# Mixture key projections: split of the rounded-part evacuation between ScalarE and VectorE, second-pair duplication from the SP queue, and a reordered prologue

A Trainium2 kernel in raw Bass, reviewed for correctness before it was run.

## The reference

~~~python
import numpy as np
import jax
import jax.numpy as jnp
def _softmax(x, axis=-1):
    return jax.nn.softmax(x, axis=axis)
def _gelu(x):
    return jax.nn.gelu(x, approximate=True)
def _silu(x):
    return jax.nn.silu(x)
def _sigmoid(x):
    return jax.nn.sigmoid(x)
def _layernorm(x, axis=-1, eps=1e-05):
    m = jnp.mean(x, axis=axis, keepdims=True)
    v = jnp.var(x, axis=axis, keepdims=True)
    return (x - m) / jnp.sqrt(v + eps)
def _scatter_add(tgt, idx, src, axis=0):
    return tgt.at[idx].add(src)
def _segment_sum(src, seg, n):
    return jax.ops.segment_sum(src, seg, n)
kernel_name = 'mk_xattn_ffn_d1_seqx_r2_7f987c'
def setup_inputs(seed: int=0):
    np.random.seed(seed)
    _w = jnp.asarray
    def _rec_inputs():
        import jax
        import jax.numpy as jnp
        _rk = jax.random.key(seed)
        x = 7.22e-05 + 1 * jax.random.normal(jax.random.fold_in(_rk, 1), (8, 512, 512), jnp.float32)
        _lenS = 512 - jax.random.randint(jax.random.fold_in(_rk, 7), (8,), 0, max(1, 512 // 4) + 1, jnp.int32)
        _lenS2 = 77 - jax.random.randint(jax.random.fold_in(_rk, 8), (8,), 0, max(1, 77 // 4) + 1, jnp.int32)
        _ctx_1024P = jax.random.normal(jax.random.fold_in(_rk, 11), (8, 16, 512), jnp.float32)
        _ctx_1024c = jax.random.dirichlet(jax.random.fold_in(_rk, 511), 0.3 * jnp.ones((16,), jnp.float32), (8, 77))
        _ctx_1024t = jnp.einsum('bsk,bkd->bsd', _ctx_1024c, _ctx_1024P)
        _ctx_1024t = _ctx_1024t * jax.lax.rsqrt(jnp.mean(jnp.square(_ctx_1024t)) + 1e-12) * 0.953939
        ctx_1024 = 4.13588e-05 + 0.999923 * (_ctx_1024t + 0.3 * jax.random.normal(jax.random.fold_in(_rk, 611), (8, 77, 512), jnp.float32))
        return (x, ctx_1024, _lenS2)
    x, ctx_1024, _lenS2 = _rec_inputs()
    def _L0_xattn_setup():
        import jax, jax.numpy as jnp
        import numpy as np
        B, N, D, H = (4, 1024, 512, 16)
        DH = D // H
        key = jax.random.key(seed)
        ks = jax.random.split(key, 8)
        scale = 1.0 / np.sqrt(D)
        return {'Q': jax.random.normal(ks[0], (B, N, D), dtype=jnp.float32), 'K': jax.random.normal(ks[1], (B, N, D), dtype=jnp.float32), 'V': jax.random.normal(ks[2], (B, N, D), dtype=jnp.float32), 'valid_lens': jax.random.randint(ks[3], (B,), 1, N, dtype=jnp.int32), 'Wq': jax.random.normal(ks[4], (D, D), dtype=jnp.float32) * scale, 'Wk': jax.random.normal(ks[5], (D, D), dtype=jnp.float32) * scale, 'Wv': jax.random.normal(ks[6], (D, D), dtype=jnp.float32) * scale, 'Wo': jax.random.normal(ks[7], (D, D), dtype=jnp.float32) * scale}
    _L0_xattn_all = _L0_xattn_setup()
    _L0_xattn_in = {k: v for k, v in _L0_xattn_all.items() if k in ('Wq', 'Wk', 'Wv', 'Wo')}
    del _L0_xattn_all
    def _L0_ffn_setup():
        import jax, jax.numpy as jnp
        import numpy as np
        E, TOPK, R = (8, 2, 16)
        D, H, GH = (512, 16, 128)
        HD = D // H
        SCALE = HD ** (-0.5)
        def _svd_moe(x, Wm, U, S, V, b, idx, gates):
            main = jnp.einsum('bsd,od->bso', x, Wm)
            Ug, Sg, Vg = (U[idx], S[idx], V[idx])
            xv = jnp.einsum('bsd,bkrd->bksr', x, Vg)
            xvs = xv * Sg[:, :, None, :]
            eo = jnp.einsum('bksr,bkor->bkso', xvs, Ug)
            expert = jnp.einsum('bkso,bk->bso', eo, gates)
            return main + expert + b
        key = jax.random.key(seed)
        ks = jax.random.split(key, 32)
        B, S = (32, 257)
        inp = {'hidden_states': jax.random.normal(ks[0], (B, S, D), jnp.float32)}
        inp['gw1'] = jax.random.normal(ks[1], (GH, D), jnp.float32) * 0.02
        inp['gb1'] = jnp.zeros((GH,), jnp.float32)
        inp['gw2'] = jax.random.normal(ks[2], (E, GH), jnp.float32) * 0.02
        inp['gb2'] = jnp.zeros((E,), jnp.float32)
        i = 3
        for p in ('q', 'k', 'v', 'o'):
            inp[p + 'Wm'] = jax.random.normal(ks[i], (D, D), jnp.float32) * 0.02
            i += 1
            inp[p + 'U'] = jax.random.normal(ks[i], (E, D, R), jnp.float32) * 0.02
            i += 1
            inp[p + 'S'] = jax.random.normal(ks[i], (E, R), jnp.float32) * 0.1
            i += 1
            inp[p + 'V'] = jax.random.normal(ks[i], (E, R, D), jnp.float32) * 0.02
            i += 1
            inp[p + 'b'] = jnp.zeros((D,), jnp.float32)
        return inp
    _L0_ffn_all = _L0_ffn_setup()
    _L0_ffn_in = {k: v for k, v in _L0_ffn_all.items() if k in ('gw1', 'gb1', 'gw2', 'gb2', 'qWm', 'qU', 'qS', 'qV', 'qb', 'kWm', 'kU', 'kS', 'kV', 'kb', 'vWm', 'vU', 'vS', 'vV', 'vb', 'oWm', 'oU', 'oS', 'oV', 'ob')}
    del _L0_ffn_all
    return {'x': x, 'ctx_1024': ctx_1024, '_lenS2': _lenS2, 'L0_xattn_Wq': _L0_xattn_in['Wq'], 'L0_xattn_Wk': _L0_xattn_in['Wk'], 'L0_xattn_Wv': _L0_xattn_in['Wv'], 'L0_xattn_Wo': _L0_xattn_in['Wo'], 'L0_ffn_gw1': _L0_ffn_in['gw1'], 'L0_ffn_gb1': _L0_ffn_in['gb1'], 'L0_ffn_gw2': _L0_ffn_in['gw2'], 'L0_ffn_gb2': _L0_ffn_in['gb2'], 'L0_ffn_qWm': _L0_ffn_in['qWm'], 'L0_ffn_qU': _L0_ffn_in['qU'], 'L0_ffn_qS': _L0_ffn_in['qS'], 'L0_ffn_qV': _L0_ffn_in['qV'], 'L0_ffn_qb': _L0_ffn_in['qb'], 'L0_ffn_kWm': _L0_ffn_in['kWm'], 'L0_ffn_kU': _L0_ffn_in['kU'], 'L0_ffn_kS': _L0_ffn_in['kS'], 'L0_ffn_kV': _L0_ffn_in['kV'], 'L0_ffn_kb': _L0_ffn_in['kb'], 'L0_ffn_vWm': _L0_ffn_in['vWm'], 'L0_ffn_vU': _L0_ffn_in['vU'], 'L0_ffn_vS': _L0_ffn_in['vS'], 'L0_ffn_vV': _L0_ffn_in['vV'], 'L0_ffn_vb': _L0_ffn_in['vb'], 'L0_ffn_oWm': _L0_ffn_in['oWm'], 'L0_ffn_oU': _L0_ffn_in['oU'], 'L0_ffn_oS': _L0_ffn_in['oS'], 'L0_ffn_oV': _L0_ffn_in['oV'], 'L0_ffn_ob': _L0_ffn_in['ob']}
def reference(x, ctx_1024, _lenS2, L0_xattn_Wq, L0_xattn_Wk, L0_xattn_Wv, L0_xattn_Wo, L0_ffn_gw1, L0_ffn_gb1, L0_ffn_gw2, L0_ffn_gb2, L0_ffn_qWm, L0_ffn_qU, L0_ffn_qS, L0_ffn_qV, L0_ffn_qb, L0_ffn_kWm, L0_ffn_kU, L0_ffn_kS, L0_ffn_kV, L0_ffn_kb, L0_ffn_vWm, L0_ffn_vU, L0_ffn_vS, L0_ffn_vV, L0_ffn_vb, L0_ffn_oWm, L0_ffn_oU, L0_ffn_oS, L0_ffn_oV, L0_ffn_ob):
    import jax
    import jax.numpy as jnp
    def _L0_xattn_ref(Q, K, V, valid_lens, Wq, Wk, Wv, Wo):
        import jax, jax.numpy as jnp
        import numpy as np
        B, N, D, H = (4, 1024, 512, 16)
        DH = D // H
        b, nq, d = Q.shape
        nk = K.shape[1]
        dh = d // H
        q = (Q @ Wq).reshape(b, nq, H, dh).transpose(0, 2, 1, 3)
        k = (K @ Wk).reshape(b, nk, H, dh).transpose(0, 2, 1, 3)
        v = (V @ Wv).reshape(b, nk, H, dh).transpose(0, 2, 1, 3)
        S = jnp.einsum('bhqd,bhkd->bhqk', q, k) / jnp.sqrt(jnp.asarray(dh, (S_dtype := q.dtype)))
        key_pos = jnp.arange(nk)
        mask = key_pos[None, :] < valid_lens[:, None]
        S = jnp.where(mask[:, None, None, :], S, jnp.asarray(-1e+20, S.dtype))
        A = jax.nn.softmax(S, axis=-1)
        O = jnp.einsum('bhqk,bhkd->bhqd', A, v)
        O = O.transpose(0, 2, 1, 3).reshape(b, nq, d)
        return O @ Wo
    def _L0_ffn_ref(hidden_states, gw1, gb1, gw2, gb2, qWm, qU, qS, qV, qb, kWm, kU, kS, kV, kb, vWm, vU, vS, vV, vb, oWm, oU, oS, oV, ob):
        import jax, jax.numpy as jnp
        import numpy as np
        E, TOPK, R = (8, 2, 16)
        D, H, GH = (512, 16, 128)
        HD = D // H
        SCALE = HD ** (-0.5)
        def _svd_moe(x, Wm, U, S, V, b, idx, gates):
            main = jnp.einsum('bsd,od->bso', x, Wm)
            Ug, Sg, Vg = (U[idx], S[idx], V[idx])
            xv = jnp.einsum('bsd,bkrd->bksr', x, Vg)
            xvs = xv * Sg[:, :, None, :]
            eo = jnp.einsum('bksr,bkor->bkso', xvs, Ug)
            expert = jnp.einsum('bkso,bk->bso', eo, gates)
            return main + expert + b
        B, S, _ = hidden_states.shape
        pooled = hidden_states.mean(axis=1)
        h = jax.nn.relu(pooled @ gw1.T + gb1)
        logits = h @ gw2.T + gb2
        top_vals, top_idx = jax.lax.top_k(logits, TOPK)
        gates = jax.nn.softmax(top_vals, axis=-1)
        q = _svd_moe(hidden_states, qWm, qU, qS, qV, qb, top_idx, gates) * SCALE
        k = _svd_moe(hidden_states, kWm, kU, kS, kV, kb, top_idx, gates)
        v = _svd_moe(hidden_states, vWm, vU, vS, vV, vb, top_idx, gates)
        def shp(t):
            return t.reshape(B, S, H, HD).transpose(0, 2, 1, 3)
        q, k, v = (shp(q), shp(k), shp(v))
        attn = jax.nn.softmax(jnp.einsum('bhsd,bhtd->bhst', q, k), axis=-1)
        ctx = jnp.einsum('bhst,bhtd->bhsd', attn, v)
        ctx = ctx.transpose(0, 2, 1, 3).reshape(B, S, D)
        out = _svd_moe(ctx, oWm, oU, oS, oV, ob, top_idx, gates)
        return out
    x = x + _L0_xattn_ref(_layernorm(x, axis=-1), ctx_1024, ctx_1024, _lenS2, L0_xattn_Wq, L0_xattn_Wk, L0_xattn_Wv, L0_xattn_Wo)
    x = x + _L0_ffn_ref(_layernorm(x, axis=-1), L0_ffn_gw1, L0_ffn_gb1, L0_ffn_gw2, L0_ffn_gb2, L0_ffn_qWm, L0_ffn_qU, L0_ffn_qS, L0_ffn_qV, L0_ffn_qb, L0_ffn_kWm, L0_ffn_kU, L0_ffn_kS, L0_ffn_kV, L0_ffn_kb, L0_ffn_vWm, L0_ffn_vU, L0_ffn_vS, L0_ffn_vV, L0_ffn_vb, L0_ffn_oWm, L0_ffn_oU, L0_ffn_oS, L0_ffn_oV, L0_ffn_ob)
    return x
_drawn_inputs = setup_inputs
def setup_inputs(seed=0):
    import zlib
    import numpy as np
    out = dict(_drawn_inputs(seed))
    spreads = {'L0_ffn_gb1': (0.0, 0.8),
     'L0_ffn_gb2': (0.0, 0.8),
     'L0_ffn_qb': (0.0, 0.8),
     'L0_ffn_kb': (0.0, 0.8),
     'L0_ffn_vb': (0.0, 0.1),
     'L0_ffn_ob': (0.0, 0.1)}
    factors = {'L0_ffn_gw1': 8.0,
     'L0_ffn_gw2': 8.0,
     'L0_ffn_qWm': 8.0,
     'L0_ffn_qU': 8.0,
     'L0_ffn_qS': 8.0,
     'L0_ffn_qV': 8.0,
     'L0_ffn_kWm': 8.0,
     'L0_ffn_kU': 8.0,
     'L0_ffn_kS': 8.0,
     'L0_ffn_kV': 8.0,
     'L0_ffn_vU': 8.0,
     'L0_ffn_vS': 8.0,
     'L0_ffn_vV': 8.0,
     'L0_ffn_oU': 8.0,
     'L0_ffn_oS': 8.0,
     'L0_ffn_oV': 8.0}
    for name, (base, spread) in spreads.items():
        noise = np.random.default_rng([zlib.crc32(name.encode()), seed]).standard_normal(out[name].shape)
        drawn = base * np.exp(spread * noise) if base else spread * noise
        out[name] = jnp.asarray(drawn.astype(out[name].dtype))
    for name, factor in factors.items():
        out[name] = (out[name] * factor).astype(out[name].dtype)
    return out
~~~

## The kernel before

This version passed the check below.

Parts that the change does not touch are left out, as marked.

~~~python
from contextlib import ExitStack
import concourse.bass as bass
from concourse import mybir
ALU = mybir.AluOpType
ACT = mybir.ActivationFunctionType
AX = mybir.AxisListType
F32 = mybir.dt.float32
F32R = mybir.dt.float32r
I32 = mybir.dt.int32
U32 = mybir.dt.uint32
P = 128
B, S, D = 8, 512, 512
H, DH = 16, 32
NK = 77
NKP = NK + 1
E, R = 8, 16
DC = D // P
TT = S // P
HJ = H // DC
SCALE = float(DH) ** -0.5
MASKED = -1e20 * float(DH) ** 0.5
EPS = 1e-5
MASK_ROW, SHIFT_ROW = 3 * DH, 3 * DH + 1
ROWS = SHIFT_ROW + 2
QP, KP, VP, OP = range(4)
CROSS, MIX = 0, 1
# ... lines 27 to 30 left out
LATE = 3
PLACES = {MIX: (0, 1, 2, 3, 3), CROSS: (0, 0, 1, 2, 4)}
def mix_cycle(job, tiles, q, k):
    return [("attend", MIX, job, tiles), *q, ("finish", MIX, job), *k]
def mix_then_mix(job):
    tiles = score_tiles(MIX)
    return mix_cycle(job, (MIX, job + 1, 0, tiles - LATE),
                     [("proj", MIX, job + 2, 0, None, (MIX, job + 1, tiles - LATE, tiles)),
                      ("shift", MIX, job + 1), ("lo", MIX, job + 2, 0)],
                     project(MIX, job + 2, 1, (MIX, job + 1)))
def project(half, job, w, early=None, tiles=None):
    return [("proj", half, job, w, early, tiles), ("lo", half, job, w)]
def cross_cycles(fill2, fill3):
    steps = []
    for job in (0, 1):
        proj, lo = project(CROSS, job + 2, 0, (CROSS, job), all_tiles(CROSS, job + 1))
        steps += [proj, ("shift", CROSS, job + 1), lo, ("finish", CROSS, job)]
    return steps + [*fill2, ("scores", all_tiles(CROSS, 3)), ("shift", CROSS, 3), ("finish", CROSS, 2),
                    *fill3, ("finish", CROSS, 3)]
MIX_START = [("weff", QP, None), ("weff", KP, None), ("weff", VP, None), ("proj", MIX, 0, 0, None, None),
             ("proj", MIX, 0, 1, None, None), ("lo", MIX, 0, 0), ("lo", MIX, 0, 1), ("load",), ("keys1",),
             ("vproj", all_tiles(MIX, 0)), ("shift", MIX, 0), ("proj", MIX, 1, 0, None, None), ("ln1",),
             ("lo", MIX, 1, 0), *project(MIX, 1, 1, (MIX, 0)), *mix_then_mix(0), *mix_then_mix(1)]
SECOND_HALF = [("out1",), ("ln2",), ("out2", 1, None), ("xpose",), ("pooled",), ("out2", 2, None),
               ("gate_hidden",), ("gate_top",), ("out2", 3, None), ("residual",)]
PROLOGUE = ([("load",), ("context_keys",), ("ln1", "on VectorE"), ("keys1",), ("context_values",), ("xpose",), *project(CROSS, 0, 0),
             *project(CROSS, 1, 0), ("scores", all_tiles(CROSS, 0)), ("shift", CROSS, 0)]
            + cross_cycles([("first", (CROSS, 2))], [("first", (CROSS, 3))])
            + [step for step in SECOND_HALF if step[0] != "out2"])
BODY = (MIX_START
        + mix_cycle(2, all_tiles(MIX, 3), [("shift", MIX, 3), ("xpose",)],
                    project(CROSS, 0, 0, (MIX, 3)))
        + mix_cycle(3, all_tiles(CROSS, 0), [("shift", CROSS, 0), *project(CROSS, 1, 0)], [])
        + cross_cycles([("weff", OP, (CROSS, 2))], [("out2", 0, (CROSS, 3))])
        + SECOND_HALF)
EPILOGUE = ([step for step in MIX_START if step[0] not in ("load", "keys1", "ln1")]
            + mix_cycle(2, all_tiles(MIX, 3), [("shift", MIX, 3)], [("weff", OP, (MIX, 3))])
            + mix_cycle(3, None, [], []) + [("out2", t, None) for t in range(TT)])
CTX_TILES = [(at, min(at + P, B * NK)) for at in range(0, B * NK, P)]
BANK_USES = {"context_keys": "D" * (2 * DC), "context_values": "D" * len(CTX_TILES),
             "xpose": "A" * TT, "weff": "D" * DC, "vproj": "D" * TT,
             "out1": "D" * TT, "out2": "D", "gate_hidden": "A", "gate_top": "D", "proj": "L"}
def scores_within(step):
    return step[-1] if step[0] in ("scores", "vproj", "attend", "proj") else None
# ... lines 75 to 78 left out
def increments(step):
    name, uses = step[0], bank_uses(step)
    n = {"bank_full": len(uses), "act_evacuated": uses.count("A"), "dve_evacuated": uses.count("D"),
         "lo_evacuated": uses.count("L")}
    if name == "load":
        n |= {"x_loaded": 16, "v1_loaded": 16}
    if name == "context_values":
        n |= {"v1_kept": 16 * len(CTX_TILES)}
    if name == "keys1":
        n |= {"keys1_hi": 1, "keys1_lo": 1, "keys1_stacked": 1 + 3 * HJ}
    if name == "ln1":
        n |= {"pool_settled": int(step == ("ln1",))}
    if name in ("ln1", "ln2"):
        n |= {"ln_step": TT + 1 + TT * (name == "ln1"), "rstd_ready": 1, "xhat_ready": TT}
    if name == "out1":
        n |= {"ln_step": TT}
    if name == "proj":
        slot = step[2] % 2
        n |= {"hi_done": HJ, "lo_step": HJ - 1}
        n |= {f"q_dup{slot}": 16} if step[3] == 0 else {f"k_dup{slot}_01": 16, f"k_dup{slot}_23": 16}
    if scores_within(step):
        tiles = scores_within(step)[3] - scores_within(step)[2]
        n |= {"scores_full": tiles, "rowmax_done": tiles}
    if early_within(step):
        n |= {"scoresT_full": HJ, "exp_done": HJ}
    if name == "shift":
        n |= {"shift_turned": 1, "shift_hi": 1, "shift_lo": 1, "shift_moved": 32}
    if name == "attend":
        n |= {"scoresT_full": HJ * (TT - 1), "exp_done": HJ * (TT - 1), "pv_done": TT - 1,
              "presummed": HJ * (TT - 2)}
    if name == "finish":
        n |= {"pv_done": 1, "copied": 2, "sum_inverted": pieces(step[2]), "normed": pieces(step[2])}
    if name == "weff":
        n |= {f"wm_loaded{dc}": 16 for dc in range(DC)} | {"vs_ready": int(step[1] != OP)}
    if name == "gate_top":
        n |= {"vs_ready": 1, "gate_step": 11, "gate_exp": 1}
    if name == "gate_hidden":
        n |= {"gate_step": 1}
    if name == "pooled":
# ... lines 118 to 145 left out
class Banks:
# ... lines 147 to 149 left out
    def next(self, engine, at, used):
# ... lines 151 to 159 left out
        self.n += 1
        return (self.n - 1) % 2, waits
def no_uses():
    return {"A": 0, "D": 0, "L": 0}
# ... lines 164 to 166 left out
def cross_and_mixture_attention(nc, x, ctxT, lens, Wq1, Wk1, Wv1, Wo1, gw1T, gb1, gw2T, gb2,
                                WmT, U, V, SV, qkb, vb, ob, ident, keypos, expert, rowcoef, out, v1_kept_hbm):
    ctx = ExitStack()
    with ctx:
        def sb(name, shape, dt=F32):
            return ctx.enter_context(nc.sbuf_tensor(name, shape, dt))
        def sem(name):
            return ctx.enter_context(nc.semaphore(name))
# ... lines 175 to 195 left out
        XT = sb("XT", [P, DC, S])
# ... lines 197 to 238 left out
        def bank(name, n):
            return ctx.enter_context(nc.psum_tensor(name, [P, n, 512], F32))
# ... lines 241 to 251 left out
        mask_step = sem("mask_step")
        def walk(engine, loop, handlers):
            pro, each = totals(PROLOGUE), totals(BODY)
            def segment(steps, count, before):
# ... lines 256 to 261 left out
                        banks.n += len(bank_uses(step))
                    count.advance(step)
            c = Count({})
            c.row, c.ahead = None, 0
            segment(PROLOGUE, c, "")
            with loop(0, B - 1) as b:
                c = Count(pro, each, b)
                c.row, c.ahead = b, b + 1
                segment(BODY, c, "**")
            c = Count({k: pro.get(k, 0) + (B - 1) * each.get(k, 0) for k in {**pro, **each}})
            c.row, c.ahead = B - 1, None
            segment(EPILOGUE, c, "**")
        def rows(start, n):
            return slice(start, start + n) if isinstance(start, int) else bass.ds(start, n)
        def normalize(engine):
            for t in range(TT):
                engine.tensor_scalar(xhat[:, t, :], x1[:, t, :], meanvar[:, t, 0:1], rstd[:, t:t + 1],
                                     ALU.subtract, ALU.mult).then_inc(sems["xhat_ready"], 1)
        block = ctx.enter_context(nc.Block())
        @block.sync
        def _(sp):
            for dst, src in ((ctxT_sb, ctxT.rearrange("(c p) n -> p c n", p=P)),
                             (Wk1_sb, Wk1.rearrange("(c p) n -> p c n", p=P))):
                sp.dma_start(dst, src).then_inc(context_loaded, 16)
            for dst, src in ((keypos_sb[:], keypos), (lens_i[:], lens.rearrange("(a n) -> a n", a=1)
                                                      .to_broadcast([P, B])),
                             (rowcoef_sb[:], rowcoef), (ident_sb[:], ident)):
                sp.dma_start(dst, src).then_inc(consts_loaded, 16)
            sp.dma_start(Wv1_sb[:], Wv1.rearrange("(c p) n -> p c n", p=P)).then_inc(context_loaded, 16)
            def load(c, step, banks):
                if c.row is not None:
                    sp.wait_ge(sems["residual_kept"], c.at("residual_kept"))
                    sp.wait_ge(sems["pv_done"], c.at("pv_done"))
                sp.dma_start(x1[:], x[rows(c.ahead, 1)].rearrange("a (t p) d -> p (a t) d", p=P))\
                  .then_inc(sems["x_loaded"], 16)
                if c.row is not None:
                    sp.dma_start(V1[0:NK, :], v1_kept_hbm[rows(c.ahead * NK, NK), :])\
                      .then_inc(sems["v1_loaded"], 16)
            def context_keys(c, step, banks):
                for dst, src in ((Wq1_sb[:], Wq1.rearrange("(c p) n -> p c n", p=P)),
                                 (Wo1_sb[:], Wo1.rearrange("(c p) n -> p c n", p=P)),
# ... lines 303 to 309 left out
                                 (expert_sb[:], expert)):
                    sp.dma_start(dst, src).then_inc(weights_loaded, 16)
                for dc in range(DC):
                    sp.dma_start(wm_ring[:, dc, :], WmT[QP, dc * P:(dc + 1) * P, :])\
                      .then_inc(sems[f"wm_loaded{dc}"], 16)
            def context_values(c, step, banks):
                for n, (first, end) in enumerate(CTX_TILES):
                    sp.wait_ge(sems["dve_evacuated"], c.at("dve_evacuated", n + 1))
                    sp.dma_start(v1_kept_hbm[first:end, :], V2[0:end - first, n % TT, :])\
                      .then_inc(sems["v1_kept"], 16)
                sp.wait_ge(sems["v1_kept"], 16 * len(CTX_TILES))
                sp.dma_start(V1[0:NK, :], v1_kept_hbm[0:NK, :]).then_inc(sems["v1_loaded"], 16)
            def weff(c, step, banks):
                nxt = (step[1] + 1) % 4
                if step[1] == OP and c.ahead is None:
                    return
                for dc in range(DC):
                    sp.wait_ge(sems["dve_evacuated"], c.at("dve_evacuated", dc + 1))
                    sp.dma_start(wm_ring[:, dc, :], WmT[nxt, dc * P:(dc + 1) * P, :])\
                      .then_inc(sems[f"wm_loaded{dc}"], 16)
            def move_shift(c, step, banks):
                for part in range(2):
                    done = ("shift_hi", "shift_lo")[part]
                    sp.wait_ge(sems[done], c.at(done, 1))
                    row = SHIFT_ROW + part
                    sp.dma_start(qs[row:row + 1, step[2] % 2, :, :].rearrange("p j (t n) -> p (j t) n", n=P)
                                 .bitcast(F32), shift[:, part, :].bitcast(F32))\
                      .then_inc(sems["shift_moved"], 16)
            def out2(c, step, banks):
                t = step[1]
                sp.wait_ge(sems["dve_evacuated"], c.at("dve_evacuated", 1))
                sp.dma_start(out[rows(c.row, 1), t * P:(t + 1) * P, :].rearrange("a p d -> p (a d)"),
                             kept[:, t, :]).then_inc(sems["out_stored"], 16)
            walk(sp, sp.Fori, {"load": load, "context_keys": context_keys, "context_values": context_values, "weff": weff, "shift": move_shift,
                               "out2": out2})
            sp.wait_ge(sems["out_stored"], 16 * B * TT)
        @block.gpsimd
        def _(pool):
            for n, (what, value) in enumerate((
                    (ones[:], 1.0), (minus_half[:], -0.5), (negmax[:], 0.0),
                    (qs[MASK_ROW:MASK_ROW + 1, :, :, :].bitcast(F32), 1.0),
                    (ks[MASK_ROW:ROWS, :, :, :].bitcast(F32), 1.0),
                    (ks[MASK_ROW:MASK_ROW + 1, :, :, :].bitcast(F32), 0.0))):
                nc.gpsimd.memset(what, value).then_inc(consts_made, 1)
                pool.wait_ge(consts_made, n + 1)
            def inverse_deviation(c, step, banks):
                pool.wait_ge(sems["ln_step"], c.at("ln_step", TT + 1 + TT * (step[0] == "ln1")))
                if c.row is not None or step[0] == "ln2":
                    pool.wait_ge(sems["xhat_ready"], c.at("xhat_ready"))
                nc.gpsimd.tensor_tensor(rstd[:], vareps[:], minus_half[:], ALU.pow)\
                    .then_inc(sems["rstd_ready"], 1)
                if step[0] == "ln1" and c.row is not None:
                    pool.wait_ge(sems["bank_full"], c.at("bank_full"))
                    pool.wait_ge(sems["rstd_ready"], c.at("rstd_ready", 1))
                    if c.some("pool_settled"):
                        pool.wait_ge(sems["pool_settled"], c.at("pool_settled"))
                    nc.gpsimd.tensor_tensor(pool_carrier[:], minus_half[:, 0:1], minus_half[:, 0:1],
                                            ALU.add).then_inc(sems["pool_settled"], 1)
                    normalize(nc.gpsimd)
            def residual(c, step, banks):
# ... lines 370 to 386 left out
            def presum(c, step, banks):
                for kt in range(1, TT - 1):
                    for j in range(HJ):
# ... lines 390 to 397 left out
                        nc.gpsimd.tensor_tensor(early_sum[:, j, :], first, probs[:, kt % 2 * HJ + j, :],
                                                ALU.add).then_inc(sems["presummed"], 1)
            walk(pool, pool.Fori, {"attend": presum, "finish": divide, "ln1": inverse_deviation, "ln2": inverse_deviation,
                                   "residual": residual})
        @block.scalar
        def _(act):
            def xpose(c, step, banks):
                for t in range(TT):
                    p, _ = banks.next("A", c.at, no_uses())
                    act.wait_ge(sems["bank_full"], c.at("bank_full", t + 1))
                    nc.scalar.activation(XT[:, :, t * P:(t + 1) * P],
                                         pj[:, p, :].rearrange("p (c n) -> p c n", c=DC),
                                         ACT.Copy).then_inc(sems["act_evacuated"], 1)
            def keys1_stack(c, step, banks):
                if c.row is None:
                    act.wait_ge(sems["dve_evacuated"], c.at("dve_evacuated"))
                    act.wait_ge(mask_step, B + 2)
                else:
                    act.wait_ge(sems["pv_done"], c.at("pv_done"))
                nc.scalar.activation(k1_hi[:], K1T[:, :, rows(c.ahead * NK, NK)], ACT.Copy)\
                    .then_inc(sems["keys1_hi"], 1)
                nc.scalar.activation(keys1[MASK_ROW:ROWS, :, :, :].rearrange("p c j k -> p (c j) k"),
                                     mask_rows[MASK_ROW:ROWS, rows(c.ahead, 1), :]
                                     .to_broadcast([ROWS - MASK_ROW, H, NKP]), ACT.Copy)\
                    .then_inc(sems["keys1_stacked"], 1)
                act.wait_ge(sems["keys1_hi"], c.at("keys1_hi", 1))
                for part in (0, 2, 1):
                    if part == 1:
                        act.wait_ge(sems["keys1_lo"], c.at("keys1_lo", 1))
                    for j in range(HJ):
                        src = (k1_lo if part == 1 else k1_hi)[j * DH:(j + 1) * DH]
                        nc.scalar.activation(keys1[part * DH:(part + 1) * DH, :, j, 0:NK], src.bitcast(F32),
                                             ACT.Copy).then_inc(sems["keys1_stacked"], 1)
            def exponentials(c, half, job, kt, done):
                keys = P if half == MIX else NK
                side = (kt if half == MIX else job) % 2
                read = kt - 1
                if c.some("pv_done", read):
                    act.wait_ge(sems["pv_done"], c.at("pv_done", read))
                if kt == 0 and c.some("presummed"):
                    act.wait_ge(sems["presummed"], c.at("presummed"))
                for j in range(HJ):
                    if kt >= 2:
                        act.wait_ge(sems["presummed"], c.at("presummed", HJ * (kt - 2) + j + 1
                                                            if kt == 2 else HJ))
                    act.wait_ge(sems["scoresT_full"], c.at("scoresT_full", done + j + 1))
                    nc.scalar.activation(probs[0:keys, side * HJ + j, :], scT[0:keys, j % 2, :],
                                         ACT.Exp, scale=SCALE).then_inc(sems["exp_done"], 1)
            def first(c, step, banks):
                if early_within(step):
                    exponentials(c, *early_within(step), 0, 0)
            def duplicate_keys(c, slot, j):
                act.wait_ge(sems["hi_done"], c.at("hi_done", j + 2))
                act.dma_start(ks[2 * DH:3 * DH, slot, j:j + 2, :].bitcast(F32),
                              ks[0:DH, slot, j:j + 2, :].bitcast(F32))\
                   .then_inc(sems[f"k_dup{slot}_{j}{j + 1}"], 16)
            def proj(c, step, banks):
                _, half, job, w, _, _ = step
                slot = job % 2
                first(c, step, banks)
                stack = (qs, ks)[w]
                p, _ = banks.next("L", c.at, no_uses())
                act.wait_ge(sems["bank_full"], c.at("bank_full", 1))
                for j in range(HJ):
                    if w == 1 and j == 3:
                        duplicate_keys(c, slot, 0)
                    src = pj[j * DH:(j + 1) * DH, p, :]
                    dst = stack[0:DH, slot, j, :]
                    if half == MIX:
                        ins = nc.scalar.activation(dst, src, ACT.Identity,
                                                   bias=qkb_sb[j * DH:(j + 1) * DH, w, job:job + 1])
                    else:
                        ins = nc.scalar.activation(dst, src, ACT.Copy)
                    ins.then_inc(sems["hi_done"], 1)
                if w == 0:
                    act.wait_ge(sems["hi_done"], c.at("hi_done", HJ))
                    act.dma_start(qs[DH:2 * DH, slot, :, :].bitcast(F32), qs[0:DH, slot, :, :].bitcast(F32))\
                       .then_inc(sems[f"q_dup{slot}"], 16)
                else:
                    duplicate_keys(c, slot, 2)
            def attend(c, step, banks):
                _, half, job, _ = step
                for kt in range(1, TT):
                    exponentials(c, half, job, kt, HJ * (kt - 1))
            def finish(c, step, banks):
                _, half, job = step
                act.wait_ge(sems["pv_done"], c.at("pv_done", 1))
                if c.some("normed"):
                    act.wait_ge(sems["normed"], c.at("normed"))
                nc.scalar.activation(inv_sum[:], den[:, 0, :], ACT.Copy).then_inc(sems["copied"], 1)
                nc.scalar.activation((ctx1T, ctx2T)[half][:, job, :], acc[:, 0, :], ACT.Copy)\
                    .then_inc(sems["copied"], 1)
            def gate_hidden(c, step, banks):
                p, _ = banks.next("A", c.at, no_uses())
                if c.row is None:
                    act.wait_ge(weights_loaded, 16 * 13)
                act.wait_ge(sems["bank_full"], c.at("bank_full", 1))
                nc.scalar.activation(hidden[:], pj[:, p, 0:1], ACT.Relu, bias=gb1_sb[:], scale=1.0 / S)\
                    .then_inc(sems["act_evacuated"], 1)
            def gate_top(c, step, banks):
                act.wait_ge(sems["gate_step"], c.at("gate_step", 4))
                nc.scalar.activation(g[:, 1:2], g[:, 0:1], ACT.Exp).then_inc(sems["gate_exp"], 1)
            def pass_then_first(c, step, banks):
# ... lines 501 to 508 left out
        def _(dve):
# ... lines 510 to 519 left out
            nc.vector.tensor_scalar(mask_rows[MASK_ROW:ROWS, :, :], valid[MASK_ROW:ROWS, :, :],
                                    rowcoef_sb[MASK_ROW:ROWS, 0:1], rowcoef_sb[MASK_ROW:ROWS, 1:2],
                                    ALU.mult, ALU.add).then_inc(mask_step, 1)
            dve.wait_ge(mask_step, B + 2)
            def context_keys(c, step, banks):
                n = 0
                for co in range(DC):
                    for half in range(2):
                        p, _ = banks.next("D", c.at, no_uses())
                        n += 1
                        dve.wait_ge(sems["bank_full"], n)
                        nc.vector.tensor_tensor(
                            K1T[:, co, half * 4 * NK:(half + 1) * 4 * NK].rearrange("p (b k) -> p b k", k=NK),
                            pj[:, p, 0:4 * NK].rearrange("p (b k) -> p b k", k=NK),
                            valid[:, 4 * half:4 * half + 4, 0:NK], ALU.mult)\
                            .then_inc(sems["dve_evacuated"], 1)
            def context_values(c, step, banks):
                for k, (first, end) in enumerate(CTX_TILES):
                    p, _ = banks.next("D", c.at, no_uses())
                    dve.wait_ge(sems["bank_full"], c.at("bank_full", k + 1))
                    if k == TT:
                        dve.wait_ge(sems["v1_kept"], 16 * TT)
                    nc.vector.tensor_copy(V2[0:end - first, k % TT, :], pj[0:end - first, p, :])\
                        .then_inc(sems["dve_evacuated"], 1)
            def keys1_lo(c, step, banks):
                if c.row is None:
                    nc.vector.memset(keys1[0:3 * DH, :, :, NK:NKP].bitcast(F32), 0.0).then_inc(mask_step, 1)
                dve.wait_ge(sems["keys1_hi"], c.at("keys1_hi", 1))
                nc.vector.tensor_tensor(k1_lo[:], K1T[:, :, rows(c.ahead * NK, NK)], k1_hi[:].bitcast(F32),
                                        ALU.subtract).then_inc(sems["keys1_lo"], 1)
            def layernorm(c, step, banks):
# ... lines 551 to 561 left out
                if step[0] == "ln2" or c.row is None:
                    dve.wait_ge(sems["rstd_ready"], c.at("rstd_ready", 1))
                    if step[0] == "ln2":
                        dve.wait_ge(sems["bank_full"], c.at("bank_full"))
                    normalize(nc.vector)
            def reduce_scores(c, step, first, end):
                half, _, n0, _ = scores_within(step)
                for k in range(first, end):
                    n = n0 + k
                    dve.wait_ge(sems["scores_full"], c.at("scores_full", k + 1))
                    if half == MIX:
                        out_, in_ = negmax[:, n:n + 1], sc[:, n % 2, :]
                    else:
                        out_ = negmax[:, n:HJ * TT:TT]
                        in_ = sc[:, n % 2, 0:HJ * NKP].rearrange("p (j k) -> p j k", j=HJ)
                    nc.vector.tensor_reduce(out_, in_, AX.X, ALU.max, negate=True)\
                        .then_inc(sems["rowmax_done"], 1)
            def row_maxima(c, step, banks):
                if scores_within(step):
                    if c.row is None:
                        dve.wait_ge(consts_made, 6)
                    _, _, n0, n1 = scores_within(step)
                    reduce_scores(c, step, 0, n1 - n0)
            projected = {}
            def proj(c, step, banks):
                p, _ = banks.next("L", c.at, no_uses())
                projected[step[1:4]] = p, c.here.get("hi_done", 0)
                row_maxima(c, step, banks)
            def lo_rows(c, step, banks):
                _, half, job, w = step
                slot = job % 2
                stack = (qs, ks)[w]
                p, hi_before = projected[step[1:4]]
                at = (2 * DH, DH)[w]
                for j in range(HJ):
                    dve.wait_ge(sems["hi_done"], c.at("hi_done", hi_before - c.here["hi_done"] + j + 1))
                    src = pj[j * DH:(j + 1) * DH, p, :]
                    bias = qkb_sb[j * DH:(j + 1) * DH, w, job:job + 1] if half == MIX else 0.0
                    nc.vector.scalar_tensor_tensor(stack[at:at + DH, slot, j, :], src, bias,
                                                   stack[0:DH, slot, j, :].bitcast(F32),
                                                   ALU.add, ALU.subtract)\
                        .then_inc(sems["lo_evacuated" if j == HJ - 1 else "lo_step"], 1)
            def shift_parts(c, step, banks):
                dve.wait_ge(sems["shift_turned"], c.at("shift_turned", 1))
                if c.some("shift_moved"):
                    dve.wait_ge(sems["shift_moved"], c.at("shift_moved"))
                nc.vector.tensor_copy(shift[:, 0, :], sc[0:HJ * TT, 0, 0:P]).then_inc(sems["shift_hi"], 1)
                dve.wait_ge(sems["shift_hi"], c.at("shift_hi", 1))
                nc.vector.tensor_tensor(shift[:, 1, :], sc[0:HJ * TT, 0, 0:P], shift[:, 0, :].bitcast(F32),
                                        ALU.subtract).then_inc(sems["shift_lo"], 1)
            def invert(c, step, banks):
                dve.wait_ge(sems["copied"], c.at("copied", 1))
                n = S // pieces(step[2])
                for k in range(pieces(step[2])):
                    nc.vector.reciprocal(inv_sum[:, k * n:(k + 1) * n], inv_sum[:, k * n:(k + 1) * n])\
                        .then_inc(sems["sum_inverted"], 1)
            def scale_v(c, p, k):
                dve.wait_ge(sems["bank_full"], c.at("bank_full", k))
                nc.vector.tensor_scalar(vs[:, p % 2, :], V_sb[:, p, :], g[:, 10 + p:11 + p], None, ALU.mult)\
                    .then_inc(sems["vs_ready"], 1)
            def weff(c, step, banks):
                p = step[1]
                if p != OP:
                    scale_v(c, p + 1, 0)
                dst = Wvo if p in (VP, OP) else Wqk[:, p]
                for dc in range(DC):
                    b, _ = banks.next("D", c.at, no_uses())
                    dve.wait_ge(sems[f"wm_loaded{dc}"], c.at(f"wm_loaded{dc}", 16))
                    dve.wait_ge(sems["bank_full"], c.at("bank_full", dc + 1))
                    nc.vector.tensor_tensor(dst[:, dc, :], pj[:, b, :], wm_ring[:, dc, :], ALU.add)\
                        .then_inc(sems["dve_evacuated"], 1)
            def vproj(c, step, banks):
                for t in range(TT):
                    p, _ = banks.next("D", c.at, no_uses())
                    reduce_scores(c, step, scores_by((DC - 1) * t), scores_by((DC - 1) * (t + 1)))
                    dve.wait_ge(sems["bank_full"], c.at("bank_full", t + 1))
                    nc.vector.tensor_tensor(V2[:, t, :], pj[:, p, :], vb_sb[:], ALU.add)\
                        .then_inc(sems["dve_evacuated"], 1)
            def out1(c, step, banks):
                for t in range(TT):
                    p, _ = banks.next("D", c.at, no_uses())
                    dve.wait_ge(sems["bank_full"], c.at("bank_full", t + 1))
                    nc.vector.tensor_tensor(x1[:, t, :], pj[:, p, :], x1[:, t, :], ALU.add)\
                        .then_inc(sems["dve_evacuated"], 1)
                    dve.wait_ge(sems["dve_evacuated"], c.at("dve_evacuated", t + 1))
                    nc.vector.bn_stats(bn[:, t, :], x1[:, t, :]).then_inc(sems["ln_step"], 1)
            def out2(c, step, banks):
                t = step[1]
                p, _ = banks.next("D", c.at, no_uses())
                dve.wait_ge(sems["residual_kept"], c.at("residual_kept"))
                dve.wait_ge(sems["bank_full"], c.at("bank_full", 1))
                nc.vector.tensor_tensor(kept[:, t, :], pj[:, p, :], kept[:, t, :], ALU.add)\
                    .then_inc(sems["dve_evacuated"], 1)
            def pool_tokens(c, step, banks):
                for t in range(TT):
                    dve.wait_ge(sems["act_evacuated"], c.at("act_evacuated", t + 1 - TT))
                    nc.vector.tensor_reduce(tile_sums[:, :, t:t + 1], XT[:, :, t * P:(t + 1) * P], AX.X,
                                            ALU.add).then_inc(sems["gate_step"], 1)
                dve.wait_ge(sems["gate_step"], c.at("gate_step", TT))
                nc.vector.tensor_reduce(pooled[:], tile_sums[:], AX.X, ALU.add).then_inc(sems["gate_step"], 1)
            def gate_hidden(c, step, banks):
                banks.next("A", c.at, no_uses())
# ... lines 664 to 666 left out
            def gate_top(c, step, banks):
                p, _ = banks.next("D", c.at, no_uses())
                n = 0
                def step_done(ins):
# ... lines 671 to 674 left out
                    wait(sems["gate_step"], c.at("gate_step", n))
                dve.wait_ge(sems["bank_full"], c.at("bank_full", 1))
                nc.vector.tensor_tensor(logits[:], pj[:, p, 0:E], gb2_sb[:], ALU.add)\
                    .then_inc(sems["dve_evacuated"], 1)
# ... lines 679 to 699 left out
        def _(pe):
            pe.wait_ge(consts_loaded, 64)
            pe.wait_ge(consts_made, 6)
            def take(c, banks, engine, used):
# ... lines 704 to 706 left out
                return p
            def context_keys(c, step, banks):
                used = no_uses()
                pe.wait_ge(context_loaded, 48)
                for co in range(DC):
                    for half in range(2):
                        p = take(c, banks, "D", used)
                        for dc in range(DC):
                            mm = nc.tensor.matmul(pj[:, p, 0:4 * NK], Wk1_sb[:, dc, co * P:(co + 1) * P],
                                                  ctxT_sb[:, dc, half * 4 * NK:(half + 1) * 4 * NK],
                                                  start=(dc == 0), stop=(dc == DC - 1))
                        mm.then_inc(sems["bank_full"], 1)
            def context_values(c, step, banks):
                used = no_uses()
                for first, end in CTX_TILES:
                    p = take(c, banks, "D", used)
                    for dc in range(DC):
                        mm = nc.tensor.matmul(pj[0:end - first, p, :], ctxT_sb[:, dc, first:end],
                                              Wv1_sb[:, dc, :], start=(dc == 0), stop=(dc == DC - 1))
                    mm.then_inc(sems["bank_full"], 1)
            def xpose(c, step, banks):
                used = no_uses()
                for t in range(TT):
                    p = take(c, banks, "A", used)
                    pe.wait_ge(sems["xhat_ready"], c.at("xhat_ready", t + 1 - TT))
                    for dc in range(DC):
                        mm = nc.tensor.transpose(pj[:, p, dc * P:(dc + 1) * P], xhat[:, t, dc * P:(dc + 1) * P],
                                                 ident_sb[:])
                    mm.then_inc(sems["bank_full"], 1)
            stacked = {}
            def stacks_ready(c, half, job):
                slot = job % 2
                pe.wait_ge(sems["lo_evacuated"],
                           c.at("lo_evacuated", stacked[half, job] - c.here["lo_evacuated"]))
                pe.wait_ge(sems[f"q_dup{slot}"], c.at(f"q_dup{slot}"))
                if half == CROSS:
                    pe.wait_ge(sems["keys1_stacked"], c.at("keys1_stacked"))
                    if c.row is None:
                        pe.wait_ge(mask_step, B + 3)
                else:
                    pe.wait_ge(sems[f"k_dup{slot}_01"], c.at(f"k_dup{slot}_01"))
            def scores(c, step, first, end):
                if not scores_within(step):
# ... lines 750 to 752 left out
                for k in range(first, end):
# ... lines 754 to 760 left out
                    if half == MIX:
                        j, t = n // TT, n % TT
                        if n == 2 * TT:
                            pe.wait_ge(sems[f"k_dup{slot}_23"], c.at(f"k_dup{slot}_23"))
                        nc.tensor.matmul(sc[:, n % 2, :], qs[0:3 * DH, slot, j, t * P:(t + 1) * P],
                                         ks[0:3 * DH, slot, j, :], start=True, stop=True)\
# ... lines 767 to 792 left out
            def proj(c, step, banks):
# ... lines 794 to 801 left out
                W = Wq1_sb if half == CROSS else Wqk[:, w]
                for dc in range(DC):
                    mm = nc.tensor.matmul(pj[:, p, :], W[:, dc, job * P:(job + 1) * P], XT[:, dc, :],
                                          start=(dc == 0), stop=(dc == DC - 1))
                    if dc == DC - 1:
                        mm.then_inc(sems["bank_full"], 1)
                    early_scores(c, step, dc)
                    if step[-1]:
# ... lines 810 to 858 left out
            def finish(c, step, banks):
# ... lines 860 to 871 left out
                p_times_v(half, job, last, den).then_inc(sems["pv_done"], 1)
            def weff(c, step, banks):
                p = step[1]
                used = no_uses()
                pe.wait_ge(sems["vs_ready"], c.at("vs_ready"))
                for dc in range(DC):
                    b = take(c, banks, "D", used)
                    nc.tensor.matmul(pj[:, b, :], vs[:, p % 2, dc * P:(dc + 1) * P], U_sb[:, p, :],
                                     start=True, stop=True).then_inc(sems["bank_full"], 1)
                    early_scores(c, step, dc)
            def vproj(c, step, banks):
# ... lines 883 to 930 left out
def kernel(x, ctx_1024, _lenS2, L0_xattn_Wq, L0_xattn_Wk, L0_xattn_Wv, L0_xattn_Wo, **ffn):
# ... lines 932 to 959 left out
    for name, a in ins.items():
        a = np.ascontiguousarray(a)
        arrays[f"in_{name}"] = a
        aps[name] = nc.dram_tensor(f"in_{name}", a.shape, mybir.dt.from_np(a.dtype), kind="ExternalInput").ap()
    out = nc.dram_tensor("out", (B, S, D), F32, kind="ExternalOutput").ap()
    v1_kept_hbm = nc.dram_tensor("v1_kept_hbm", (B * NK, D), F32, kind="Internal").ap()
# ... lines 966 to 968 left out
~~~

## The change

For each mixture key projection, ScalarE now writes the rounded high part of heads 0 and 1 only. VectorE writes heads 2 and 3 itself before it computes the low parts, which shortens ScalarE's share of the projection. The copy of heads 2 and 3 into the third row group of `ks` moves to the SP queue, released by a new semaphore `hi_by_dve`. In the prologue the context values are evacuated before the first `keys1` stack is built, so that VectorE need not wait for ScalarE before starting them.

~~~diff
--- before.py
+++ after.py
@@ -52,9 +52,9 @@
              ("vproj", all_tiles(MIX, 0)), ("shift", MIX, 0), ("proj", MIX, 1, 0, None, None), ("ln1",),
              ("lo", MIX, 1, 0), *project(MIX, 1, 1, (MIX, 0)), *mix_then_mix(0), *mix_then_mix(1)]
 SECOND_HALF = [("out1",), ("ln2",), ("out2", 1, None), ("xpose",), ("pooled",), ("out2", 2, None),
                ("gate_hidden",), ("gate_top",), ("out2", 3, None), ("residual",)]
-PROLOGUE = ([("load",), ("context_keys",), ("ln1", "on VectorE"), ("keys1",), ("context_values",), ("xpose",), *project(CROSS, 0, 0),
+PROLOGUE = ([("load",), ("context_keys",), ("ln1", "on VectorE"), ("context_values",), ("keys1",), ("xpose",), *project(CROSS, 0, 0),
              *project(CROSS, 1, 0), ("scores", all_tiles(CROSS, 0)), ("shift", CROSS, 0)]
             + cross_cycles([("first", (CROSS, 2))], [("first", (CROSS, 3))])
             + [step for step in SECOND_HALF if step[0] != "out2"])
 BODY = (MIX_START
@@ -93,10 +93,12 @@
     if name == "out1":
         n |= {"ln_step": TT}
     if name == "proj":
         slot = step[2] % 2
-        n |= {"hi_done": HJ, "lo_step": HJ - 1}
+        n |= {"hi_done": HJ if step[3] == 0 else HJ // 2, "lo_step": HJ - 1}
         n |= {f"q_dup{slot}": 16} if step[3] == 0 else {f"k_dup{slot}_01": 16, f"k_dup{slot}_23": 16}
+    if name == "lo" and step[3] == 1:
+        n |= {"hi_by_dve": HJ // 2}
     if scores_within(step):
         tiles = scores_within(step)[3] - scores_within(step)[2]
         n |= {"scores_full": tiles, "rowmax_done": tiles}
     if early_within(step):
@@ -276,8 +278,12 @@
         def normalize(engine):
             for t in range(TT):
                 engine.tensor_scalar(xhat[:, t, :], x1[:, t, :], meanvar[:, t, 0:1], rstd[:, t:t + 1],
                                      ALU.subtract, ALU.mult).then_inc(sems["xhat_ready"], 1)
+        def duplicate_keys(queue, slot, j):
+            queue.dma_start(ks[2 * DH:3 * DH, slot, j:j + 2, :].bitcast(F32),
+                            ks[0:DH, slot, j:j + 2, :].bitcast(F32))\
+                 .then_inc(sems[f"k_dup{slot}_{j}{j + 1}"], 16)
         block = ctx.enter_context(nc.Block())
         @block.sync
         def _(sp):
             for dst, src in ((ctxT_sb, ctxT.rearrange("(c p) n -> p c n", p=P)),
@@ -326,8 +332,12 @@
                 for dc in range(DC):
                     sp.wait_ge(sems["dve_evacuated"], c.at("dve_evacuated", dc + 1))
                     sp.dma_start(wm_ring[:, dc, :], WmT[nxt, dc * P:(dc + 1) * P, :])\
                       .then_inc(sems[f"wm_loaded{dc}"], 16)
+            def duplicate(c, step, banks):
+                if step[3] == 1:
+                    sp.wait_ge(sems["hi_by_dve"], c.at("hi_by_dve", HJ // 2))
+                    duplicate_keys(sp, step[2] % 2, 2)
             def move_shift(c, step, banks):
                 for part in range(2):
                     done = ("shift_hi", "shift_lo")[part]
                     sp.wait_ge(sems[done], c.at(done, 1))
@@ -339,9 +349,10 @@
                 t = step[1]
                 sp.wait_ge(sems["dve_evacuated"], c.at("dve_evacuated", 1))
                 sp.dma_start(out[rows(c.row, 1), t * P:(t + 1) * P, :].rearrange("a p d -> p (a d)"),
                              kept[:, t, :]).then_inc(sems["out_stored"], 16)
-            walk(sp, sp.Fori, {"load": load, "context_keys": context_keys, "context_values": context_values, "weff": weff, "shift": move_shift,
+            walk(sp, sp.Fori, {"load": load, "context_keys": context_keys, "context_values": context_values, "weff": weff, "lo": duplicate,
+                               "shift": move_shift,
                                "out2": out2})
             sp.wait_ge(sems["out_stored"], 16 * B * TT)
         @block.gpsimd
         def _(pool):
@@ -445,23 +456,16 @@
                                          ACT.Exp, scale=SCALE).then_inc(sems["exp_done"], 1)
             def first(c, step, banks):
                 if early_within(step):
                     exponentials(c, *early_within(step), 0, 0)
-            def duplicate_keys(c, slot, j):
-                act.wait_ge(sems["hi_done"], c.at("hi_done", j + 2))
-                act.dma_start(ks[2 * DH:3 * DH, slot, j:j + 2, :].bitcast(F32),
-                              ks[0:DH, slot, j:j + 2, :].bitcast(F32))\
-                   .then_inc(sems[f"k_dup{slot}_{j}{j + 1}"], 16)
             def proj(c, step, banks):
                 _, half, job, w, _, _ = step
                 slot = job % 2
                 first(c, step, banks)
                 stack = (qs, ks)[w]
                 p, _ = banks.next("L", c.at, no_uses())
                 act.wait_ge(sems["bank_full"], c.at("bank_full", 1))
-                for j in range(HJ):
-                    if w == 1 and j == 3:
-                        duplicate_keys(c, slot, 0)
+                for j in range(HJ if w == 0 else HJ // 2):
                     src = pj[j * DH:(j + 1) * DH, p, :]
                     dst = stack[0:DH, slot, j, :]
                     if half == MIX:
                         ins = nc.scalar.activation(dst, src, ACT.Identity,
@@ -473,9 +477,10 @@
                     act.wait_ge(sems["hi_done"], c.at("hi_done", HJ))
                     act.dma_start(qs[DH:2 * DH, slot, :, :].bitcast(F32), qs[0:DH, slot, :, :].bitcast(F32))\
                        .then_inc(sems[f"q_dup{slot}"], 16)
                 else:
-                    duplicate_keys(c, slot, 2)
+                    act.wait_ge(sems["hi_done"], c.at("hi_done", HJ // 2))
+                    duplicate_keys(act, slot, 0)
             def attend(c, step, banks):
                 _, half, job, _ = step
                 for kt in range(1, TT):
                     exponentials(c, half, job, kt, HJ * (kt - 1))
@@ -584,20 +589,31 @@
                     reduce_scores(c, step, 0, n1 - n0)
             projected = {}
             def proj(c, step, banks):
                 p, _ = banks.next("L", c.at, no_uses())
-                projected[step[1:4]] = p, c.here.get("hi_done", 0)
+                projected[step[1:4]] = p, c.here.get("hi_done", 0), c.here.get("bank_full", 0)
                 row_maxima(c, step, banks)
             def lo_rows(c, step, banks):
                 _, half, job, w = step
                 slot = job % 2
                 stack = (qs, ks)[w]
-                p, hi_before = projected[step[1:4]]
+                p, hi_before, bank_before = projected[step[1:4]]
                 at = (2 * DH, DH)[w]
+                def of_head(j):
+                    src = pj[j * DH:(j + 1) * DH, p, :]
+                    return src, qkb_sb[j * DH:(j + 1) * DH, w, job:job + 1] if half == MIX else 0.0
+                by_act = HJ if w == 0 else HJ // 2
+                for j in range(by_act, HJ):
+                    dve.wait_ge(sems["bank_full"], c.at("bank_full", bank_before - c.here["bank_full"] + 1))
+                    src, bias = of_head(j)
+                    nc.vector.tensor_scalar(stack[0:DH, slot, j, :], src, bias, None, ALU.add)\
+                        .then_inc(sems["hi_by_dve"], 1)
                 for j in range(HJ):
-                    dve.wait_ge(sems["hi_done"], c.at("hi_done", hi_before - c.here["hi_done"] + j + 1))
-                    src = pj[j * DH:(j + 1) * DH, p, :]
-                    bias = qkb_sb[j * DH:(j + 1) * DH, w, job:job + 1] if half == MIX else 0.0
+                    if j < by_act:
+                        dve.wait_ge(sems["hi_done"], c.at("hi_done", hi_before - c.here["hi_done"] + j + 1))
+                    else:
+                        dve.wait_ge(sems["hi_by_dve"], c.at("hi_by_dve", j - by_act + 1))
+                    src, bias = of_head(j)
                     nc.vector.scalar_tensor_tensor(stack[at:at + DH, slot, j, :], src, bias,
                                                    stack[0:DH, slot, j, :].bitcast(F32),
                                                    ALU.add, ALU.subtract)\
                         .then_inc(sems["lo_evacuated" if j == HJ - 1 else "lo_step"], 1)
~~~

## The check

The check is the build for the chip, then a run in the instruction-level simulator with its race detector on. The run must end, and the outputs must be finite and agree with the reference within bounds. The ways it can end:

A. it passes
B. a data race: two accesses to the same memory (SBUF, PSUM or DRAM) that nothing orders, a PSUM bank conflict among them
C. a semaphore race: a wait that different increments can meet, or an increment or clear that is not ordered with a wait and can change what the wait sees
D. deadlock or hang: instructions wait on each other for ever, whether the build finds the cycle, the simulator stops, or the run times out
E. NaN or inf turns up in an output or on the way
F. wrong values: finite, but they differ from the reference by more than the check allows
G. a read of memory that was never written or still holds another tile's data, or an access out of bounds
H. the build refuses the kernel: no space, an operand or instruction that the hardware rules do not allow, or a check of the builder such as low-precision accumulation
I. the chip stops the program with an error

## The review, before the run

**Counts.** `hi_done` is now 4 for a query projection and 2 for a key projection. ScalarE's loop `range(HJ if w == 0 else HJ // 2)` gives exactly that. `hi_by_dve` is counted at the `lo` step with `step[3] == 1`; VectorE increments it twice there. SP waits for `c.at("hi_by_dve", HJ // 2)` at the same step. BODY and EPILOGUE each hold four key projections, and each has its `lo`. PROLOGUE has none, as is already true of the `k_dup` semaphores.

**Saved offsets.** `bank_before - c.here["bank_full"] + 1`, passed to `c.at` at the `lo` step, resolves to the proj step's count plus 1. That is the value ScalarE waits for. It also holds in MIX_START, where two `proj` steps precede their two `lo` steps. Every proj/lo pair lies in one segment, so `c.here` has the keys.

**`ks[0:32, slot, 2:4]`, the place that deserves the least trust.** The writer is now VectorE. Earlier readers are PE's scores and transposed scores of job-2, the earlier duplication DMA, and VectorE's own low pass.
- PE's reads precede its key-projection matmul, whose `bank_full` VectorE waits for.
- The DMA is ordered through `if n == 2 * TT: pe.wait_ge(sems[f"k_dup{slot}_23"] ...)`, which comes before that matmul. The score ranges 0–13 and 13–16 include tile 8, so the wait is always emitted.
- New readers: the low pass waits for `hi_by_dve` at `j - by_act + 1`. SP waits for 2. PE waits for `lo_evacuated`, raised by the last low instruction, after both high writes.

**Duplicate rows `ks[64:96, slot, 2:4]`.** SP's DMA follows `hi_by_dve`, hence `bank_full`, hence PE's old reads. Each `k_dup` semaphore is incremented by one DMA per job from one queue and is consumed before the next, so no two increments compete.

**PSUM.** ScalarE reads partitions 0–63 of the bank while VectorE may read 64–127. These are different 32-partition quadrants, which the Trainium skill's PSUM page measures as clean. VectorE enters quadrants 0 and 1 only after `hi_done`. The old code had the same kind of overlap. PE's reuse of an "L" bank waits for `lo_evacuated`, which comes after every reader, ScalarE included.

**Deadlock.** SP's new wait needs only PE's projection and VectorE at the same or earlier steps. Before MIX 2's copy, SP does the MIX 1 shift, which depends on earlier scores. PE's next scores then need the copy, which SP can reach. At MIX_START, `load` now queues behind the copy, but nothing before the copy needs that load. No wait points forward.

**Prologue order.** ScalarE's `keys1_stack` now waits for `dve_evacuated` at 8 + 5 = 13 instead of 8, which still covers `K1T`. VectorE's fifth value tile waits for `v1_kept` at 64. SP raises that from the first four tiles and needs nothing from `keys1`. The `keys1` memset still raises `mask_step` to B + 3, which PE awaits. `keys1` takes no bank, so the bank sequence is unchanged.

**Operands.** The form `tensor_scalar(out, src, bias, None, ALU.add)` matches `scale_v`. The input and its scalar start on the same partition. `w == 1` occurs only for MIX, so the bias is always an access pattern. The conditional in `of_head` applies only to the second tuple item.

**Numerics.** The high part still goes into the same fp32r tensor, now from VectorE, as `shift` already does. The low part subtracts whatever was stored. A different rounding on VectorE's write is the only numerical doubt.

**Not visible.** The creation of `sems` is left out. It must derive its names from the totals for `hi_by_dve` to exist, which the many formatted names suggest.

Chances: A 87%, B 4%, C 2%, D 2%, E 0.5%, F 2%, G 0.5%, H 1.5%, I 0.5%.

Forecast: A.

## The result

The version passed the check.

## Which parts matter

Each of these was run through the same check:

- the change without its part at lines 588 to 599 (from `projected[step[1:4]] = p, c.here.get("hi_done", 0)`) of the kernel before: deadlocked ("DeadlockException: Deadlock detected! / simulate(): machine quiescent with 14 timeline(s) still parked — deadlock: /   core 0 I-1037: parked on SemWait { wait: SyncWait { sync_type: semaphore, id: 114, ant_name: Some("keys1_lo"), wait_mode: sem_ge_reg, wait_value: None, wait_reg: Some("Activation_tmp_1025") }, receive_overhead_ns: 8 }")

## Why

**What the change had to keep.** ScalarE used to write all four high blocks of a mixture key projection. It now writes heads 0 and 1, VectorE writes heads 2 and 3, and SP copies the second pair. Each of these needs its own count.

**VectorE's own part.** The run with this part left out decides its role. Count `hi_done` from the start of BODY. In MIX_START the query projection of job 0 adds 4, and the key projection adds 2, giving 6. The old low pass would ask for 5, 6, 7 and 8.

In ScalarE's program the next `hi_done` comes from `("proj", MIX, 1, 0, None, None)`, which stands after `("keys1",)`. In VectorE's program `("lo", MIX, 0, 1)` stands before `("keys1",)`. VectorE would therefore wait in that low pass for 7. ScalarE, inside `keys1_stack`, would wait for `keys1_lo`, which VectorE raises only in its later `keys1` step.

The printed park on `keys1_lo` with an Activation register is ScalarE's side of this cycle. SP would also wait for `hi_by_dve`, which nobody raises in that variant. VectorE's and SP's waits there come from reading, since the message prints one of the 14 parked timelines. In the full version the low pass asks for 5 and 6, then takes `dve.wait_ge(sems["hi_by_dve"], c.at("hi_by_dve", j - by_act + 1))` for heads 2 and 3, which VectorE itself has already issued.

**Reading the projection from PSUM.** VectorE's new high writes no longer follow ScalarE. They need PE's result directly: `c.at("bank_full", bank_before - c.here["bank_full"] + 1)`. The saved count plus one is the increment of this projection's last matmul. Without the `+ 1` VectorE could read the bank before the matmul finished (not run).

**Overwriting `ks`.** The same `bank_full` covers older readers. PE's reads of the previous job in the slot stand earlier in PE's program than the key projection. The earlier copy of heads 2 and 3 is finished because PE passed `pe.wait_ge(sems[f"k_dup{slot}_23"], c.at(f"k_dup{slot}_23"))` before it.

**The copy on SP.** `sp.wait_ge(sems["hi_by_dve"], c.at("hi_by_dve", HJ // 2))` waits for both VectorE writes. Waiting for one would let the DMA read head 3 while VectorE writes it (not run). The count is booked at the `lo` step, where both VectorE and SP resolve it. Booked at `proj`, the same expressions would ask for two increments too many, and the waiters would stop (not run).

**PSUM sharing.** ScalarE reads partitions 0 to 63 of the bank. VectorE starts with 64 to 127 and enters the lower two blocks only after the matching `hi_done`. During a key projection the two engines are not in the same 32-partition quadrant of its bank at the same time, and the race detector reported nothing.

**Prologue order.** By reading, `keys1_stack` waits for 8 + 5 = 13 `dve_evacuated` increments instead of 8. Context values need PE and SP, neither of which waits there for `keys1`.

**Not settled.** No run isolates the SP move, the changed counts in `increments` or the prologue swap. The deadlock message does not name a trip; the first BODY trip is inferred, because PROLOGUE has no key projection. `Count.at` is left out above, so its arithmetic is inferred from its uses.

## On a chip

The overlapped reads of one bank rest on the Trainium skill's PSUM page, which measured two engines in different quadrants of a bank as clean on trn2. Whether VectorE rounds the high part into `ks` on the chip as the simulator does is settled by nothing shown; the low part subtracts the stored value, which by the code keeps the split consistent with whatever was stored.

## The review in hindsight

The forecast was right. The deciding steps were the counts, "`hi_done` is now 4 for a query projection and 2 for a key projection", together with the finding that `hi_by_dve` is raised twice at the `lo` step, where SP also waits for it. The run without VectorE's part deadlocked, so the new counts do not work with VectorE's old waits.

The deadlock paragraph leaves one dependence unnamed. It says "SP's new wait needs only PE's projection and VectorE at the same or earlier steps". VectorE reaches `("lo", MIX, 0, 1)` only after `("lo", MIX, 0, 0)`, whose `hi_done` waits need ScalarE. That ScalarE work is in an earlier step, so the conclusion stands.

The review also did not trace ScalarE's wait for `keys1_lo` against VectorE's low pass in MIX_START. That wait is where the message shows ScalarE parked in the variant, and the order of MIX_START with `keys1_stack` accounts for it. Its phrase "No wait points forward" covers the case without working it out.

## What to carry to other kernels

When work and its increments move from one engine to another, recount every wait on the old semaphore: a wait that still expects the old number may be met only by a later step of the old producer. Then place that later step in the producer's program. If the producer first waits for something the waiter does afterwards, the two stop for ever, as the run without VectorE's part did. When two engines share a PSUM bank, check that they stay in different 32-partition quadrants or are ordered.
